# Low-rank weight products over two PSUM banks, and the first hidden tile of the down projection prepared inside the last attention pair

A Trainium2 kernel in raw Bass, reviewed for correctness before it was run.

## The reference

~~~python
import numpy as np
import jax
import jax.numpy as jnp
def _softmax(x, axis=-1):
    return jax.nn.softmax(x, axis=axis)
def _gelu(x):
    return jax.nn.gelu(x, approximate=True)
def _silu(x):
    return jax.nn.silu(x)
def _sigmoid(x):
    return jax.nn.sigmoid(x)
def _layernorm(x, axis=-1, eps=1e-05):
    m = jnp.mean(x, axis=axis, keepdims=True)
    v = jnp.var(x, axis=axis, keepdims=True)
    return (x - m) / jnp.sqrt(v + eps)
def _scatter_add(tgt, idx, src, axis=0):
    return tgt.at[idx].add(src)
def _segment_sum(src, seg, n):
    return jax.ops.segment_sum(src, seg, n)
kernel_name = 'mk_seq_preln_d1_jaxref_r2_746ca2'
def setup_inputs(seed: int=0):
    np.random.seed(seed)
    _w = jnp.asarray
    def _L0_attn_setup():
        import jax, jax.numpy as jnp
        import numpy as np
        B, S, E, H = (2, 1024, 512, 16)
        HD = E // H
        LAMBDA_INIT = 0.8
        EPS = 1e-06
        key = jax.random.key(seed)
        ks = jax.random.split(key, 8)
        return {'x': jax.random.normal(ks[0], (B, S, E), dtype=jnp.float32), 'w_qkv': jax.random.normal(ks[1], (E, 3 * E), dtype=jnp.float32) * E ** (-0.5), 'wo': jax.random.normal(ks[2], (E, E), dtype=jnp.float32) * E ** (-0.5), 'lambda_q1': jax.random.normal(ks[3], (HD,), dtype=jnp.float32) * 0.1, 'lambda_q2': jax.random.normal(ks[4], (HD,), dtype=jnp.float32) * 0.1, 'lambda_k1': jax.random.normal(ks[5], (HD,), dtype=jnp.float32) * 0.1, 'lambda_k2': jax.random.normal(ks[6], (HD,), dtype=jnp.float32) * 0.1, 'norm_w': jnp.ones((H, HD), dtype=jnp.float32)}
    _L0_attn_in = _L0_attn_setup()
    def _L0_ffn_setup():
        import jax, jax.numpy as jnp
        import numpy as np
        def _bitlinear(x, w_latent):
            scale = jax.lax.stop_gradient(jnp.clip(jnp.mean(jnp.abs(w_latent), axis=1, keepdims=True), 1e-05, None))
            tern = jnp.clip(jnp.round(w_latent / scale), -1.0, 1.0)
            w = w_latent + jax.lax.stop_gradient(tern - w_latent)
            return x @ (w * scale).T
        key = jax.random.key(seed)
        ks = jax.random.split(key, 6)
        dim, hidden, rank = (512, 2048, 16)
        B, S = (4, 2048)
        x = jax.random.normal(ks[0], (B, S, dim), dtype=jnp.float32)
        w_fc = 0.02 * jax.random.normal(ks[1], (hidden, dim), dtype=jnp.float32)
        w_proj = 0.02 * jax.random.normal(ks[2], (dim, hidden), dtype=jnp.float32)
        u = 0.02 * jax.random.normal(ks[3], (hidden, rank), dtype=jnp.float32)
        v = 0.02 * jax.random.normal(ks[4], (rank, dim), dtype=jnp.float32)
        fast_b = jax.random.normal(ks[5], (rank, rank), dtype=jnp.float32)
        gate = jnp.float32(0.05)
        return {'x': x, 'fast_b': fast_b, 'w_fc': w_fc, 'w_proj': w_proj, 'u': u, 'v': v, 'gate': gate}
    _L0_ffn_in = _L0_ffn_setup()
    _d = {'L0_attn_x': _L0_attn_in['x'], 'L0_attn_w_qkv': _L0_attn_in['w_qkv'], 'L0_attn_wo': _L0_attn_in['wo'], 'L0_attn_lambda_q1': _L0_attn_in['lambda_q1'], 'L0_attn_lambda_q2': _L0_attn_in['lambda_q2'], 'L0_attn_lambda_k1': _L0_attn_in['lambda_k1'], 'L0_attn_lambda_k2': _L0_attn_in['lambda_k2'], 'L0_attn_norm_w': _L0_attn_in['norm_w'], 'L0_ffn_fast_b': _L0_ffn_in['fast_b'], 'L0_ffn_w_fc': _L0_ffn_in['w_fc'], 'L0_ffn_w_proj': _L0_ffn_in['w_proj'], 'L0_ffn_u': _L0_ffn_in['u'], 'L0_ffn_v': _L0_ffn_in['v'], 'L0_ffn_gate': _L0_ffn_in['gate']}
    _x0 = _d['L0_attn_x']
    _d['L0_attn_x'] = jax.random.normal(jax.random.fold_in(jax.random.key(seed), 1), (8, 1024, 512), dtype=_x0.dtype)
    del _x0
    return _d
def reference(L0_attn_x, L0_attn_w_qkv, L0_attn_wo, L0_attn_lambda_q1, L0_attn_lambda_q2, L0_attn_lambda_k1, L0_attn_lambda_k2, L0_attn_norm_w, L0_ffn_fast_b, L0_ffn_w_fc, L0_ffn_w_proj, L0_ffn_u, L0_ffn_v, L0_ffn_gate):
    def _L0_attn_ref(x, w_qkv, wo, lambda_q1, lambda_q2, lambda_k1, lambda_k2, norm_w):
        import jax, jax.numpy as jnp
        import numpy as np
        B, S, E, H = (2, 1024, 512, 16)
        HD = E // H
        LAMBDA_INIT = 0.8
        EPS = 1e-06
        b, s, e = x.shape
        qkv = x @ w_qkv
        q, k, v = jnp.split(qkv, 3, axis=-1)
        def to_heads(t):
            return t.reshape(b, s, H, HD).transpose(0, 2, 1, 3)
        q, k, v = (to_heads(q), to_heads(k), to_heads(v))
        q1, q2 = jnp.split(q, 2, axis=-1)
        k1, k2 = jnp.split(k, 2, axis=-1)
        scale = 1.0 / jnp.sqrt(jnp.asarray(HD, dtype=x.dtype))
        a1 = jax.nn.softmax(jnp.einsum('bhsd,bhtd->bhst', q1, k1) * scale, axis=-1)
        a2 = jax.nn.softmax(jnp.einsum('bhsd,bhtd->bhst', q2, k2) * scale, axis=-1)
        lam = jnp.exp(jnp.dot(lambda_q1, lambda_k1)) - jnp.exp(jnp.dot(lambda_q2, lambda_k2)) + LAMBDA_INIT
        a = a1 - lam * a2
        out = jnp.einsum('bhst,bhtd->bhsd', a, v)
        rms = jnp.sqrt(jnp.mean(out * out, axis=-1, keepdims=True) + EPS)
        out_n = out / rms * norm_w[None, :, None, :] * (1.0 - LAMBDA_INIT)
        out_cat = out_n.reshape(b, H * s, HD)
        out_final = out_cat.transpose(0, 2, 1).reshape(b, s, e)
        return out_final @ wo
    def _L0_ffn_ref(x, fast_b, w_fc, w_proj, u, v, gate):
        import jax, jax.numpy as jnp
        import numpy as np
        def _bitlinear(x, w_latent):
            scale = jax.lax.stop_gradient(jnp.clip(jnp.mean(jnp.abs(w_latent), axis=1, keepdims=True), 1e-05, None))
            tern = jnp.clip(jnp.round(w_latent / scale), -1.0, 1.0)
            w = w_latent + jax.lax.stop_gradient(tern - w_latent)
            return x @ (w * scale).T
        h = _bitlinear(x, w_fc) + gate * (x @ v.T @ fast_b.T @ u.T)
        r = jnp.maximum(h, 0.0)
        return _bitlinear(r * r, w_proj)
    x = L0_attn_x
    x = x + _L0_attn_ref(_layernorm(x, axis=-1), L0_attn_w_qkv, L0_attn_wo, L0_attn_lambda_q1, L0_attn_lambda_q2, L0_attn_lambda_k1, L0_attn_lambda_k2, L0_attn_norm_w)
    x = x + _L0_ffn_ref(_layernorm(x, axis=-1), L0_ffn_fast_b, L0_ffn_w_fc, L0_ffn_w_proj, L0_ffn_u, L0_ffn_v, L0_ffn_gate)
    return x
_drawn_inputs = setup_inputs
def setup_inputs(seed=0):
    import zlib
    import numpy as np
    out = dict(_drawn_inputs(seed))
    spreads = {'L0_attn_norm_w': (1.0, 0.2)}
    factors = {'L0_attn_lambda_q1': 2.892,
     'L0_attn_lambda_k1': 5.667,
     'L0_attn_lambda_k2': 3.179,
     'L0_ffn_fast_b': 8.0,
     'L0_ffn_u': 8.0,
     'L0_ffn_v': 8.0}
    for name, (base, spread) in spreads.items():
        noise = np.random.default_rng([zlib.crc32(name.encode()), seed]).standard_normal(out[name].shape)
        drawn = base * np.exp(spread * noise) if base else spread * noise
        out[name] = jnp.asarray(drawn.astype(out[name].dtype))
    for name, factor in factors.items():
        out[name] = (out[name] * factor).astype(out[name].dtype)
    return out
~~~

## The kernel before

This version passed the check below.

Parts that the change does not touch are left out, as marked.

~~~python
import numpy as np
import concourse.bass as bass
from concourse import mybir
from contextlib import ExitStack
F32 = mybir.dt.float32
FR = mybir.dt.float32r
BF16 = mybir.dt.bfloat16
I32 = mybir.dt.int32
ALU = mybir.AluOpType
ACT = mybir.ActivationFunctionType
AX = mybir.AxisListType
B, S, E, H, HD = 8, 1024, 512, 16, 32
HID, RANK = 2048, 16
NP = H // 2
G = 16 * NP
SCALE = float(1.0 / np.sqrt(np.float32(HD)))
LAMBDA_INIT = 0.8
SAFE, TINY = 41.0, 2.0 ** -10
RING, NPB = 2, 4
NPAIR = B * NP
NSLOT = 16 * NPAIR
NC = 2 * B
NB2 = B * S // 512
TILES = (0, 4, 1, 5, 2, 6, 3, 7)
PIECES = {0: (0, 0, 6), 1: (0, 6, 12), 2: (1, 0, 8), 3: (1, 8, 12), 4: (2, 0, 6), 5: (2, 6, 12)}
UP_PIECES = {0: ((0, 0, 6),), 1: ((0, 6, 9), (1, 0, 3)), 2: ((1, 3, 9),), 3: ((2, 0, 6),), 4: ((2, 6, 9), (3, 0, 3)),
             5: ((3, 3, 9),)}
TILE_BANK = (6, 7, 6)
ORDER = ((0, 1, 8, 2, 3, 9, 4, 5, 10, 6, 7, 11), (0, 1, 8, 2, 3, 4, 5, 6, 7, 9, 10, 11))
STG = 8
FIRST_TURN = (6, 5)
ROWS = 50
LOWP = NPAIR - NP
UPP = LOWP + 1
NUP = 4 * (NPAIR - UPP)
MAGIC = 12582912.0
UNIT_AT = (7, 9, 11, 12)
TURN_P, SUM_P, PROJ_P = 1, 17, 33
def n_half(gg, c):
    return 2 * gg + c + 1
def n_add(P, j, t):
    return (2 * P + j) * 7 + max(t, 1)
def rows_bank(n, k):
    return 6 + k % 2
def sum_bank(P, j):
    return 6 if j == 0 and P >= UPP else 7
def tile_of(m):
    return 2 * m if m < 4 else 2 * (m - 4) + 1
def kind_of(T):
    C, i = divmod(T, 12)
    return C, ORDER[C % 2][i]
def shift_bank(P):
    return 0 if P else 4
def turned(P):
    return min(12 + P, 4 * NC + 8)
def part_of(P):
    return (P // 4 + 3, P % 4) if P // 4 + 3 < NC + 2 else None
def build(nc, x, wqkv, wo, lq1, lq2, lk1, lk2, norm_w, fast_b, w_fc, w_proj, u, v, gate, out):
    x2d = nc.dram_tensor("x2_scratch", [B * S, E], F32, kind="Internal").ap()
    qsc = nc.dram_tensor("q_scratch", [2, 4, 8, 2, 16, S], F32, kind="Internal").ap()
    ksc = nc.dram_tensor("k_scratch", [2, 4, 8, 2, 16, S], F32, kind="Internal").ap()
    vsc = nc.dram_tensor("v_scratch", [2, NP, 128, 8, 64], F32, kind="Internal").ap()
    rsc = nc.dram_tensor("r_scratch", [NUP, 128, 512], F32, kind="Internal").ap()
    tna = nc.dram_tensor("t_scratch", [4, 128, HID], BF16, kind="Internal").ap()
    ttd = nc.dram_tensor("tt_scratch", [4, 128, 16, 128], BF16, kind="Internal").ap()
    tpd = nc.dram_tensor("tp_scratch", [128, 16, E], BF16, kind="Internal").ap()
    out_rows = out.rearrange("b s e -> (b s) e")
    with ExitStack() as top:
        ps = top.enter_context(nc.psum_tensor("ps", [128, 8, 512], F32))
        def sem(name):
            return top.enter_context(nc.semaphore(name))
        def sbuf(ctx, name, shape, dt=F32):
            return ctx.enter_context(nc.sbuf_tensor(name, shape, dt))
# ... lines 74 to 263 left out
        def gpsimd_program(e):
# ... lines 265 to 298 left out
            for t8 in range(8):
                e.tensor_scalar(fbm[:, t8, :], fba[:], ind[:, t8:t8 + 1], None, ALU.mult).then_inc(s_fbm, 1)
            pool_part_apply(e, LOWP - 1)
            e.wait_ge(s_tile, 24 * B)
            e.memset(vrep[:], 0.0).then_inc(s_pool, 1)
            for i in range(4):
                e.dma_start(tT[:, 4 * i:4 * i + 4, :, :].rearrange("p t k n -> p (t k n)"),
                            ttd[i].rearrange("p t n -> p (t n)")).then_inc(s_tTl[i], 16)
            pool_part_apply(e, LOWP)
            e.wait_ge(s_vtv, 1)
            e.wait_ge(s_w2p, 4)
            pool_load_projection(e, 3)
            for P in range(UPP, LOWP + 4):
                pool_part_apply(e, P)
            e.wait_ge(s_xt, 4 * NC + 8)
            pool_load_projection(e, 2)
            e.wait_ge(s_up, 16)
            pool_load_projection(e, 0)
            pool_load_projection(e, 1)
            e.memset(on1[:], 1.0).then_inc(s_pool, 1)
            for uu in range(7):
                pool_load_up(e, uu)
            for r in range(2):
                e.wait_ge(s_rbs[r], 16 * (NUP // 2))
            e.wait_ge(s_scl, 8 + 6)
            for n in range(4):
                e.tensor_scalar(dg[:, n, :], ident[:], scp[:, 0, n:n + 1], None, ALU.mult).then_inc(s_dg, 1)
            for uu in range(7, NUP):
                pool_load_up(e, uu)
            for rt in range(2):
                add_residual(e, NB2 - 1, rt)
        def n_magnitudes(v):
            return 23 * (v // 8) + 3 * (v % 8) + 2
        def pool_magnitudes(e, v):
            i, a = divmod(v, 8)
# ... lines 334 to 337 left out
            if a:
                e.tensor_tensor(wa[:], wt[:], wa[:], ALU.subtract).then_inc(s_ps, 1)
                e.wait_ge(s_ps, c + 2)
                e.tensor_tensor(wb[:], wb[:], wa[:], ALU.add).then_inc(s_ps, 1)
            else:
                if i:
                    e.wait_ge(s_scl, 8 + i)
                e.tensor_tensor(wb[:], wt[:], wa[:], ALU.subtract).then_inc(s_ps, 1)
        def pool_ternary(e, v):
            i = v // 4
# ... lines 348 to 353 left out
            if v:
                e.wait_ge(s_tu, 16 * (8 + v))
            e.tensor_scalar(tb[:], wp[:], MAGIC, None, ALU.subtract).then_inc(s_tb, 1)
        def pool_load_up(e, uu):
            e.wait_ge(s_rbs[uu % 2], 16 * (uu // 2 + 1))
            if uu >= 4:
                e.wait_ge(s_sb, uu - 3)
            else:
                e.wait_ge(s_sum, 2 * NPAIR - 1)
            e.dma_start(rbl[:, uu % 4, :], rsc[uu]).then_inc(s_rbl[uu % 4], 16)
        def pool_load_projection(e, g):
            e.dma_start(tP[:, 4 * g:4 * g + 4, :].rearrange("p k n -> p (k n)"),
# ... lines 366 to 410 left out
        def sync_load_qk(e, P):
# ... lines 412 to 416 left out
            if P >= RING:
                e.wait_ge(s_sc, n_half(16 * (P - RING) + 15, 1))
                e.wait_ge(s_shift[r], 64 * (P // RING))
            else:
# ... lines 421 to 431 left out
        def sync_load_v(e, P, half):
            b, q = divmod(P, NP)
            r, t0 = P % RING, 4 * half
            V = (2 * b + half) * 4 + 3
# ... lines 436 to 440 left out
        def sync_shift(e, P):
# ... lines 442 to 444 left out
            if P >= RING:
                e.wait_ge(s_sc, n_half(16 * (P - RING) + 15, 1))
            for hh in range(2):
                for c in range(2):
# ... lines 449 to 516 left out
        def sync_rows(e, n):
# ... lines 518 to 522 left out
            else:
                e.wait_ge(s_sc, 2 * NSLOT)
            e.dma_start(x2[(n + 1) % 3][:], x2d[n * 512:(n + 1) * 512, :].rearrange("(t p) e -> p t e", p=128)) \
                .then_inc(s_x2l[(n + 1) % 3], 16)
# ... lines 527 to 658 left out
        def pe_flag(e, b, n):
            bk = 6 if b else 5
            if n == 0:
# ... lines 662 to 664 left out
                else:
                    e.wait_ge(s_xtl, 10)
                e.matmul(ps[0:8, bk, 0:4], ind[:], nmx[:, 24:28], start=True, stop=True).then_inc(s_flp, 1)
            else:
                e.wait_ge(s_flv, 6 * b + 4)
                e.matmul(ps[0:1, bk, 8:9], nfl[0:8, 4:5], ones[0:8, 0:1], start=True, stop=True).then_inc(s_flp, 1)
        def load_flag(e, b):
            e.wait_ge(s_flv, 6 * b + 5)
            return e.value_load(fl[0:1, 0:1], min_val=0, max_val=8)
        def pe_shift(e, flag, P):
            r, base_pe, base_dve, b0 = P % RING, 33 * P, 34 * P, shift_bank(P)
            with e.If(flag > 0):
                e.wait_ge(s_ring[r], 128 * (P // RING + 1))
                if P:
                    e.wait_ge(s_exp, n_half(16 * (P - 1) + 11, 0))
                else:
                    e.wait_ge(s_xtl, 12)
# ... lines 682 to 696 left out
        def pe_score(e, P, k, c):
# ... lines 698 to 701 left out
            if gg:
                e.wait_ge(s_exp, n_half(gg - 1, c))
            elif c == 0:
                e.wait_ge(s_ql, 16)
                e.wait_ge(s_v, 8)
            for hh in range(2):
                rows = slice(64 * hh, 64 * hh + ROWS)
                ins = e.matmul(ps[:, 2 * c + hh, :], kst[rows, r, j, t * 128:(t + 1) * 128],
                               qst[rows, r, j, c * 512:(c + 1) * 512], start=True, stop=True)
            ins.then_inc(s_sc, 1)
        def pe_pv(e, gg):
            P, k = divmod(gg, 16)
            j, t, r, sl = k // 8, k % 8, P % RING, gg % NPB
            e.wait_ge(s_exp, n_half(gg, 1))
            if k == 0:
                e.wait_ge(s_va[r], 16 * (P // RING + 1))
            if k == 4:
                e.wait_ge(s_vb[r], 16 * (P // RING + 1))
            if t == 0:
# ... lines 721 to 724 left out
                if j == 0:
                    e.wait_ge(s_xtl, turned(P))
                elif P:
                    e.wait_ge(s_osq, P)
            for hh in range(2):
                for c in range(2):
                    c4 = 2 * hh + c
                    ins = e.matmul(ps[32 * c4:32 * c4 + 32, 4 + j, :], vst[:, r, t, 32 * hh:32 * hh + 32],
                                   pr[:, sl, c, hh, :], start=(t == 0), stop=(t == 7), skip_group_check=True)
            ins.then_inc(s_pv, 1)
        def pe_sum(e, X, j):
            e.wait_ge(s_add, n_add(X, j, 7))
            if j == 0:
                e.wait_ge(s_rln, 2 * X)
                if 3 * X + 24 < 24 * B:
                    tile_read(e, 3 * X + 25)
                elif X >= UPP:
                    e.wait_ge(s_rb, 4 * (X - UPP) + 3)
            else:
                e.wait_ge(s_rln, 2 * X + 1)
                if X >= 2:
                    e.wait_ge(s_x2v, X - 1)
            for hh in range(2):
                for c in range(2):
                    c4 = 2 * hh + c
                    t = e.matmul(ps[32 * c4:32 * c4 + 32, sum_bank(X, j), :], ones[:],
                                 acc[:, j, (2 * c + hh) * 512:(2 * c + hh + 1) * 512], start=True, stop=True,
                                 skip_group_check=True)
            t.then_inc(s_sum, 1)
        def pe_post(e, X, d):
            if not 0 <= X < NPAIR:
                return
            if d == 3:
                e.wait_ge(s_ot, X + 1)
# ... lines 759 to 761 left out
            if d in (14, 15):
                if d == 14:
                    e.wait_ge(s_otl, X + 1)
                    if X >= NPAIR - 2:
                        e.wait_ge(s_rln, 2 * NPAIR)
                    elif X + 2 >= UPP:
                        e.wait_ge(s_rb, 4 * (X + 2 - UPP) + 4)
                    else:
                        e.wait_ge(s_rln, 2 * X + 5)
                    e.wait_ge(s_wol, 1)
                    if X:
# ... lines 773 to 794 left out
        def pe_early_up(e, P, a, n0, n1):
            uu = 4 * (P - UPP) + a
            n, i = divmod(uu, 16)
            if n0 == 0:
                if a == 0 and P == UPP:
                    e.wait_ge(s_za, 2)
                    e.wait_ge(s_zv, 2)
                    e.wait_ge(s_w2v, 4)
                elif a == 0:
                    e.wait_ge(s_rln, 2 * P - 1)
                    if P == UPP + 4:
                        e.wait_ge(s_za, 4)
                        e.wait_ge(s_zv, 4)
                elif a == 1:
                    e.wait_ge(s_rln, 2 * P)
                else:
                    e.wait_ge(s_rb, uu - 1)
# ... lines 812 to 816 left out
        def pe_late_up(e, n, i):
# ... lines 818 to 826 left out
            pe_up(e, n, i, 4 + uu % 2, 0, 9)
        def pe_down(e, n, i):
            uu = n * 16 + i
            e.wait_ge(s_hl, uu + 1)
            if uu == 0:
                e.wait_ge(s_exp, 2 * NSLOT)
# ... lines 833 to 859 left out
        def pe_low_rank(e, n):
# ... lines 861 to 866 left out
            elif n == 1:
                e.wait_ge(s_rln, 2 * (LOWP + 4) + 1)
            i = 0
            for k in range(4):
# ... lines 871 to 879 left out
                                ident[:])
            t.then_inc(s_utp, 1)
        def pe_low_rank_v(e):
            e.wait_ge(s_w2v, 4)
            e.wait_ge(s_vr, 16 * 4)
            for k in range(4):
                t = e.transpose(ps[:, 6, k * 128:(k + 1) * 128], vrep[:, k * 128:(k + 1) * 128], ident[:])
            t.then_inc(s_vp, 1)
        def pe_low_rank_weights(e, n):
            if n == 0:
                e.wait_ge(s_utv, 1)
                e.wait_ge(s_fbm, 8)
            else:
                e.wait_ge(s_w2v, n)
            for t4 in range(4):
                i = 4 * n + t4
                t = e.matmul(ps[:, 6, t4 * 128:(t4 + 1) * 128], fbm[:, i % 8, :], ut[:, i // 8, :], start=True, stop=True)
            t.then_inc(s_w2p, 1)
        def pe_row_scales(e):
            e.wait_ge(s_pool, 12)
            e.wait_ge(s_dg, 4)
            e.wait_ge(s_rln, 2 * NPAIR - 1)
            e.matmul(ps[:, 6, :], on1[:], dg[:].rearrange("p a n -> p (a n)"), start=True, stop=True).then_inc(s_prp, 1)
        def tensor_program(e):
            e.wait_ge(s_pool, 7)
            for k in range(4):
                pe_turn(e, 0, k, k)
            for T in range(24):
                C, i = divmod(T, 12)
# ... lines 909 to 927 left out
            for P in range(NPAIR):
                q = P % NP
                for d in range(8):
# ... lines 931 to 944 left out
                    if d in PIECES and 3 * P + 24 < 24 * B:
                        a, n0, n1 = PIECES[d]
                        T = 24 + 3 * P + a
                        if n0 == 0:
                            if a == 1:
                                e.wait_ge(s_rln, 2 * P)
                                e.wait_ge(s_flv, 5)
                                e.wait_ge(s_xtl, 12)
# ... lines 953 to 977 left out
                            flag = load_flag(e, P // NP + 1)
                    if d == 6 and part_of(P):
                        pe_part(e, P)
                    pe_posts(e, P, d)
                    if d == 5 and P + 1 < NPAIR:
                        pe_shift(e, flag, P + 1)
                    pe_score(e, P, k + 1, 1)
                    if gg + 2 < NSLOT:
                        pe_score(e, (gg + 2) // 16, (gg + 2) % 16, 0)
            pe_pv(e, NSLOT - 3)
            pe_pv(e, NSLOT - 2)
            pe_pv(e, NSLOT - 1)
            pe_sum(e, NPAIR - 1, 1)
            for n in range(NB2):
                for i in range(16):
                    if 16 * n + i >= NUP:
                        pe_late_up(e, n, i)
                    if n == NB2 - 1 and i >= 14:
                        if i == 15:
                            pe_down(e, n, 13)
                            pe_down(e, n, 14)
                    elif i:
                        pe_down(e, n, i - 1)
                    elif n:
                        pe_down(e, n - 1, 15)
                    if n == 0 and i == 8:
                        pe_row_scales(e)
                    if n == 0 and i in (3, 10):
                        pe_post(e, NPAIR - 2 + i // 10, 14)
                        pe_post(e, NPAIR - 2 + i // 10, 15)
                    if n == 0 and i == 4:
                        pe_post(e, NPAIR - 1, 3)
                    if 1 <= n < NB2 - 1:
                        if i in (10, 12):
                            for k in range(i - 10, i - 8):
                                pe_turn_rows(e, n + 1, k)
                        if i == 14:
                            pe_low_rank(e, n + 1)
            pe_down(e, NB2 - 1, 15)
        def act_ln(e, C, mv_, ln_, rs_):
            e.wait_ge(s_lnv, 16 * C + 8)
# ... lines 1019 to 1021 left out
        def act_turn(e, C, k, bk):
            e.wait_ge(s_xt, 4 * C + k + 1)
            if C >= 2 and k == 0:
                e.wait_ge(s_tile, 12 * (C - 1))
            e.activation(xhi(C)[:, k, :], ps[:, bk, :], ACT.Copy).then_inc(s_xth, 1)
        def act_part_ln(e, w):
            e.wait_ge(s_pnv, 8 * w + 5)
# ... lines 1029 to 1031 left out
        def act_part(e, P):
# ... lines 1033 to 1036 left out
            e.activation(xhi(C)[:, :, st * 128:(st + 1) * 128], ps[:, 4, :].rearrange("p (k n) -> p k n", k=4),
                         ACT.Copy).then_inc(s_xth, 1)
        def act_tile(e, T, bk):
            C, i = kind_of(T)
            e.wait_ge(s_tile, T + 1)
            if i < 8:
                Q = C * 8 + i
# ... lines 1044 to 1052 left out
                elif Q == 17:
                    e.wait_ge(s_vsg[1], 16 * 4)
                e.activation(stage(Q)[:, 0, :], ps[:, bk, :], ACT.Copy).then_inc(s_qh, 1)
            else:
                V = 4 * C + i - 8
                if V >= 2 and V != 7:
                    e.wait_ge(s_vsg[V % 2], 16 * (V // 2))
                e.activation(stage_v(V), ps[:, bk, :], ACT.Copy, scale=TINY).then_inc(s_v, 1)
        def act_exp(e, P, k, c):
            gg = 16 * P + k
            sl = gg % NPB
            e.wait_ge(s_sc, n_half(gg, c))
            if c == 0:
                if gg >= NPB:
# ... lines 1067 to 1069 left out
                else:
                    for slot in range(2 * gg, 2 * gg + 2):
                        Q = STG + (slot + 2) % STG
# ... lines 1073 to 1075 left out
        def act_sum_ln(e, X, j):
            e.wait_ge(s_sum, 2 * X + j + 1)
            if X:
                e.wait_ge(s_ot, X)
            e.activation(rl[:, j, :], ps[:, sum_bank(X, j), :], ACT.Ln, scale=TINY).then_inc(s_rln, 1)
        def act_sum_exp(e, X, j):
            e.wait_ge(s_rln, 2 * X + j + 1)
            e.activation(rl[:, j, :], rl[:, j, :], ACT.Exp, scale=-1.0).then_inc(s_rex, 1)
        def act_post(e, X, d, half):
# ... lines 1085 to 1089 left out
            if d == 4 and half == 0:
# ... lines 1091 to 1093 left out
                else:
                    e.wait_ge(s_lamv, 7)
                e.activation(on[:], ps[:, 5, :], ACT.Copy).then_inc(s_raw, 1)
            if d == 4 and half == 1:
                if X:
                    e.wait_ge(s_ssq, X)
                else:
                    e.wait_ge(s_tna[2], 16)
                e.activation(sq[:], ps[:, 5, :], ACT.Square).then_inc(s_osq, 1)
            if d == 6 and half == 1:
                e.wait_ge(s_ssq, X + 1)
# ... lines 1105 to 1109 left out
            if d == 8 and half == 1:
# ... lines 1111 to 1113 left out
                else:
                    e.wait_ge(s_tna[3], 16)
                e.activation(oth[:], on[:].rearrange("p (k n) -> p k n", k=4), ACT.Copy).then_inc(s_oth, 1)
        def act_posts(e, P, d, half):
            for a in range(3, 0, -1):
# ... lines 1119 to 1121 left out
            if i:
                e.wait_ge(s_abs, i)
            for a in range(4):
                col, cs = 4 * i + a, slice(a * 512, a * 512 + 512)
                t = e.activation(junk[:, cs], wf[i][:, cs], ACT.Abs, accum_out=scf[:, 3, col:col + 1])
            t.then_inc(s_abs, 1)
        def act_ternary(e, i):
            e.wait_ge(s_rnd, i + 1)
            e.wait_ge(s_abs, i + 1)
            e.activation(tt[i][:], wf[i][:], ACT.Sign, bias=magic).then_inc(s_tern, 1)
        def act_low_rank_weights(e, n):
            e.wait_ge(s_w2p, n + 1)
            e.activation(w2s[:, n * 512:(n + 1) * 512], ps[:, 6, :], ACT.Copy).then_inc(s_w2a, 1)
        def act_low_rank_v(e):
            e.wait_ge(s_vp, 1)
            vps = ps[:, 6, :].rearrange("p (k n) -> p k n", k=4)
            e.activation(vth[:, :, 0:96], vps[:, :, 0:96], ACT.Copy)
            e.activation(vtl[:, :, 96:128], vps[:, :, 96:128], ACT.Copy).then_inc(s_vta, 1)
        def act_early_relu(e, P, a):
            uu = 4 * (P - UPP) + a
            e.wait_ge(s_up, uu + 1)
            if uu >= 2:
                e.wait_ge(s_rbs[uu % 2], 16 * (uu // 2))
            else:
                e.wait_ge(s_vsg[uu], 16 * 2 * NC)
            e.activation(rbs[:, uu % 2, :], ps[:, 6 + a % 2, :], ACT.Relu, scale=scf[:, 0, uu % 16:uu % 16 + 1]) \
                .then_inc(s_rb, 1)
        def act_turn_rows(e, n, k):
            e.wait_ge(s_yt, 4 * (n - 2) + k + 1)
            if n >= 4 and k == 0:
                e.wait_ge(s_up, 16 * (n - 1))
            e.activation(yh[:, n % 2, k, :], ps[:, rows_bank(n, k), :], ACT.Copy).then_inc(s_yh, 1)
        def act_low_rank(e, n):
            e.wait_ge(s_zp, n + 1)
            if n >= 2:
                e.wait_ge(s_up, 16 * (n - 1))
            e.activation(zt[0:64, n % 2, :], ps[0:64, 6, :], ACT.Copy).then_inc(s_za, 1)
            if n:
                e.wait_ge(s_zv, 2 * n)
            e.activation(zq[64:96, :], ps[64:96, 6, :], ACT.Copy).then_inc(s_za, 1)
        def scalar_program(e):
            e.preload_act_table_set("natural_log_exp_and_others")
            e.wait_ge(s_pool, 4)
            act_ln(e, 0, mv, ln_t, rs)
            for k in range(4):
                e.wait_ge(s_w[k], 16)
                e.activation(wqh[:, k, :], wst[:, k, :], ACT.Copy).then_inc(s_wh, 1)
            for k in range(4):
                act_turn(e, 0, k, k)
            for T in range(24):
# ... lines 1172 to 1187 left out
                if T == 22:
                    e.wait_ge(s_wo, 16)
                    for r in range(2):
                        e.wait_ge(s_tna[r], 16)
                    e.activation(woh[:], wos, ACT.Copy).then_inc(s_woh, 1)
            for P in range(NPAIR):
                w, more = P // 4, 3 * P + 24 < 24 * B
                for d in range(8):
# ... lines 1196 to 1206 left out
                        act_tile(e, 24 + 3 * P + d // 2, TILE_BANK[d // 2])
                    if d == 6 and part_of(P):
                        act_part(e, P)
                    if P == LOWP and 2 <= d < 6:
                        act_low_rank_weights(e, d - 2)
                    if P == LOWP and d == 6:
                        act_low_rank_v(e)
                    if d == 7 and P in (LOWP, LOWP + 4):
                        act_low_rank(e, (P - LOWP) // 4)
                    if P >= UPP and d in (1, 2, 4, 5):
                        act_early_relu(e, P, (1, 2, 4, 5).index(d))
                    act_posts(e, P, d, 1)
                    act_exp(e, P, k + 1, 1)
            for n in range(NB2):
                for i in range(16):
                    uu = n * 16 + i
                    if uu >= NUP:
                        e.wait_ge(s_up, uu + 1)
                        if uu >= NUP + 2:
                            e.wait_ge(s_sb, uu - 1)
                        e.activation(rb[:, uu % 2, :], ps[:, 4 + uu % 2, :], ACT.Relu, scale=scf[:, 0, i:i + 1]) \
                            .then_inc(s_rb, 1)
                    else:
                        e.wait_ge(s_rbl[uu % 4], 16 * (uu // 4 + 1))
                        if uu >= 2:
                            e.wait_ge(s_hl, uu - 1)
                        e.activation(sb2[uu % 2][:], rbl[:, uu % 4, :], ACT.Square).then_inc(s_sb, 1)
                    e.wait_ge(s_sb, uu + 1)
                    if uu >= 3:
                        wait_down(e, uu - 3)
                    e.activation(hh_[:, uu % 3, :], sb2[uu % 2][:], ACT.Copy).then_inc(s_hh, 1)
                    if uu == 0:
                        act_post(e, NPAIR - 2, 8, 1)
                    if uu == 1:
                        act_post(e, NPAIR - 1, 1, 0)
                    if uu == 6:
                        act_post(e, NPAIR - 1, 4, 0)
                        act_post(e, NPAIR - 1, 4, 1)
                    if uu == 7:
                        act_post(e, NPAIR - 1, 6, 1)
                    if uu == 8:
                        act_post(e, NPAIR - 1, 8, 1)
                    if uu == 11:
                        act_ln(e, 3, mv2, ln2, rs2)
                    if 1 <= n < NB2 - 1:
                        if i == 6 and n > 1:
                            act_ln(e, 3 + n - 1, mv2, ln2, rs2)
                        if i in (10, 12):
                            for k in range(i - 10, i - 8):
                                act_turn_rows(e, n + 1, k)
                        if i == 14:
                            act_low_rank(e, n + 1)
        def wait_down(e, uu):
            n, i = divmod(uu, 16)
            if i == 15:
                e.wait_ge(s_dfin, 4 * n + 4)
            else:
                e.wait_ge(s_dn, 15 * n + i + 1)
        def dve_stats(e, C, i, xin_, st_):
            e.bn_stats(st_[:, i, :], xin_[:, i, :]).then_inc(s_lnv, 1)
        def dve_gather(e, C, st_, mv_):
            for i in range(4):
                e.wait_ge(s_lnv, 16 * C + i + 1)
                e.bn_aggr(mv_[:, i, :], st_[:, i, :]).then_inc(s_lnv, 1)
        def dve_newton(e, C, mv_, ln_, rs_):
# ... lines 1272 to 1304 left out
        def dve_turn(e, C, k, bk):
            e.wait_ge(s_xth, 4 * C + k + 1)
            e.tensor_tensor(xlo(C)[:, k, :], ps[:, bk, :], xhi(C)[:, k, :], ALU.subtract).then_inc(s_xtl, 1)
        def dve_part_stats(e, P):
            C, st = P // 4 + 3, P % 4
# ... lines 1310 to 1332 left out
        def dve_turn_part(e, P):
# ... lines 1334 to 1336 left out
            e.tensor_tensor(xlo(C)[:, :, cols], ps[:, 4, :].rearrange("p (k n) -> p k n", k=4), xhi(C)[:, :, cols],
                            ALU.subtract).then_inc(s_xtl, 1)
        def dve_low(e, T, bk):
            C, i = kind_of(T)
            if i < 8:
                Q = C * 8 + i
                e.wait_ge(s_qh, Q + 1)
                e.tensor_tensor(stage(Q)[:, 1, :], ps[:, bk, :], stage(Q)[:, 0, :], ALU.subtract).then_inc(s_ql, 1)
        def dve_bound(e, T):
            C, i = kind_of(T)
# ... lines 1347 to 1372 left out
        def dve_shift(e, flag, P):
            base_pe, base_dve, b0 = 33 * P, 34 * P, shift_bank(P)
            with e.If(flag > 0):
# ... lines 1376 to 1385 left out
                e.scalar_tensor_tensor(out=mh[:, 1, :], in0=ps[0:32, b0, 0:128], scalar=-1.0, in1=mh[:, 0, :], op0=ALU.mult,
                                       op1=ALU.subtract).then_inc(s_gdve, 1)
            with e.Else():
                e.sem_inc(s_gdve, 34)
        def dve_add(e, P, k):
# ... lines 1391 to 1393 left out
            sl = gg % NPB
            e.wait_ge(s_exp, n_half(gg, 1))
            new = pr[:, sl].rearrange("p c h n -> p (c h n)")
            if t == 1:
# ... lines 1398 to 1450 left out
        def dve_ternary(e, i):
            cols = slice(4 * i, 4 * i + 4)
            e.wait_ge(s_abs, i + 1)
            e.tensor_scalar(scf[:, 0, cols], scf[:, 3, cols], 1.0 / E, 1e-5, ALU.mult, ALU.max).then_inc(s_scl, 1)
            e.wait_ge(s_scl, 2 * i + 1)
            e.reciprocal(scf[:, 1, cols], scf[:, 0, cols]).then_inc(s_scl, 1)
            e.wait_ge(s_scl, 2 * i + 2)
            for a in range(4):
# ... lines 1459 to 1467 left out
            e.wait_ge(s_scl, 8 + 5)
            e.reciprocal(scp[:, 1, :], scp[:, 0, :]).then_inc(s_scl, 1)
        def dve_low_rank_u(e):
            e.wait_ge(s_scl, 8)
            e.wait_ge(s_small, 16 * 5)
            e.tensor_scalar(scf[:, 2, :], scf[:, 1, :], gatec, None, ALU.mult).then_inc(s_lru, 1)
            e.wait_ge(s_lru, 1)
            e.wait_ge(s_u, 16)
            e.tensor_tensor(us[:], us[:], scf[:, 2, :].unsqueeze(2).broadcast_to([128, 16, RANK]), ALU.mult).then_inc(s_us, 1)
        def dve_low_rank_weights(e, n):
            e.wait_ge(s_w2a, n + 1)
            rw, cols = slice(32, 64), slice(n * 512, (n + 1) * 512)
            e.tensor_tensor(w2s[rw, cols], ps[rw, 6, :], w2s[rw, cols], ALU.subtract).then_inc(s_w2v, 1)
        def dve_low_rank_v(e):
            e.wait_ge(s_vta, 1)
            low = slice(96, 128)
            e.tensor_tensor(vth[:, :, low], ps[:, 6, :].rearrange("p (k n) -> p k n", k=4)[:, :, low], vtl[:, :, low],
                            ALU.subtract).then_inc(s_vtv, 1)
        def vector_program(e):
            e.memset(ones[:], 1.0).then_inc(s_cst, 1)
            e.memset(mx[:], 0.0).then_inc(s_cst, 1)
            for n in range(5):
                dve_ln_step(e, 0, n)
            for n in range(6, 11):
                dve_ln_step(e, 0, n)
            for k in range(4):
                e.wait_ge(s_wh, k + 1)
                e.tensor_tensor(wql[:, k, 0:2 * E], wst[:, k, 0:2 * E], wqh[:, k, 0:2 * E], ALU.subtract).then_inc(s_wl, 1)
                dve_turn(e, 0, k, k)
            for k in range(4):
                e.tensor_tensor(wql[:, k, 2 * E:3 * E], wst[:, k, 2 * E:3 * E], wqh[:, k, 2 * E:3 * E], ALU.subtract) \
                    .then_inc(s_wl, 1)
            for T in range(24):
# ... lines 1501 to 1511 left out
                if T == 6:
                    e.wait_ge(s_lame, 1)
                    e.tensor_tensor(dt_[:, 4:5], dt_[:, 3:4], dt_[:, 2:3], ALU.subtract).then_inc(s_lamv, 1)
                    e.wait_ge(s_lamv, 5)
                    e.tensor_scalar(neglam, dt_[:, 4:5], -LAMBDA_INIT, None, ALU.add).then_inc(s_lamv, 1)
# ... lines 1517 to 1532 left out
            e.wait_ge(s_woh, 1)
            e.tensor_tensor(wol[:], wos, woh[:], ALU.subtract).then_inc(s_wol, 1)
            for P in range(NPAIR):
                w, q, more = P // 4, P % NP, 3 * P + 24 < 24 * B
                for d in range(8):
                    for half in range(2):
# ... lines 1539 to 1564 left out
                        if P == LOWP and (d, half) == (1, 0):
                            e.wait_ge(s_utp, 1)
                            stored(e, 8 * NC - 2)
                            stored(e, 8 * NC - 1)
                            e.tensor_copy(ut[:].rearrange("p g n -> p (g n)"), ps[:, 6, 0:256]).then_inc(s_utv, 1)
                        if P == LOWP and 2 <= d < 6 and half == 1:
                            dve_low_rank_weights(e, d - 2)
                        if P == LOWP and (d, half) == (6, 1):
                            dve_low_rank_v(e)
                        if P in (LOWP, LOWP + 4) and (d, half) == (7, 1):
                            dve_low_rank(e, (P - LOWP) // 4)
                        dve_add(e, P, 2 * d + half)
                        if q == NP - 1 and P + 1 < NPAIR and (d, half) == (4, 0):
                            flag = load_flag(e, P // NP + 1)
                        if P + 1 < NPAIR and (d, half) == (5, 0):
                            dve_shift(e, flag, P + 1)
            for n in range(NB2):
                for i in range(16):
                    uu = n * 16 + i
                    if uu >= NUP:
                        e.wait_ge(s_rb, uu + 1)
                        e.wait_ge(s_hh, uu - 1)
                        e.tensor_tensor(sb2[uu % 2][:], rb[:, uu % 2, :], rb[:, uu % 2, :], ALU.mult).then_inc(s_sb, 1)
                    if i == 0 and n:
                        for rt in range(2):
                            dve_finish(e, n - 1, rt)
                    e.wait_ge(s_hh, uu + 1)
                    e.tensor_tensor(hl_[:, uu % 3, :], sb2[uu % 2][:], hh_[:, uu % 3, :], ALU.subtract) \
                        .then_inc(s_hl, 1)
                    if uu == 0:
                        dve_post(e, NPAIR - 2, 9, 1)
                    if uu == 1:
                        dve_post(e, NPAIR - 1, 1, 0)
                    if uu == 9:
                        e.wait_ge(s_prp, 1)
                        e.tensor_copy(prow[:], ps[:, 6, :]).then_inc(s_prow, 1)
                    if uu == 6:
                        dve_post(e, NPAIR - 1, 5, 1)
                        dve_post(e, NPAIR - 2, 15, 2)
                    if uu == 7:
                        dve_post(e, NPAIR - 1, 7, 1)
# ... lines 1606 to 1619 left out
                        if i >= 5 and n > 1:
                            for s in range(3 * (i - 5), min(3 * (i - 5) + 3, 11)):
                                dve_ln_step(e, 3 + n - 1, s)
                        if i in (10, 12):
                            for k in range(i - 10, i - 8):
                                dve_turn_rows(e, n + 1, k)
                        if i == 14:
                            dve_low_rank(e, n + 1)
            for rt in range(4):
                dve_finish(e, NB2 - 1, rt)
            for rt in range(2, 4):
                add_residual(e, NB2 - 1, rt)
        def dve_turn_rows(e, n, k):
            e.wait_ge(s_yh, 4 * (n - 2) + k + 1)
            e.tensor_tensor(yl[:, n % 2, k, :], ps[:, rows_bank(n, k), :], yh[:, n % 2, k, :], ALU.subtract).then_inc(s_yl, 1)
        def dve_low_rank(e, n):
            e.wait_ge(s_za, 2 * (n + 1))
            e.tensor_tensor(zt[64:96, n % 2, :], ps[64:96, 6, :], zq[64:96, :], ALU.subtract).then_inc(s_zv, 1)
            e.tensor_copy(zt[96:128, n % 2, :], ps[96:128, 6, :]).then_inc(s_zv, 1)
        def dve_finish(e, n, rt):
            e.wait_ge(s_dfin, 4 * n + rt + 1)
            if n:
                e.wait_ge(s_out[rt], 16 * n)
            else:
                e.wait_ge(s_owo, NPAIR)
# ... lines 1645 to 1657 left out
_INS = ['L0_attn_x', 'L0_attn_w_qkv', 'L0_attn_wo', 'L0_attn_lambda_q1', 'L0_attn_lambda_q2', 'L0_attn_lambda_k1',
        'L0_attn_lambda_k2', 'L0_attn_norm_w', 'L0_ffn_fast_b', 'L0_ffn_w_fc', 'L0_ffn_w_proj', 'L0_ffn_u', 'L0_ffn_v',
        'L0_ffn_gate']
_OUTS = [((B, S, E), 'float32')]
def kernel(**inputs):
# ... lines 1663 to 1668 left out
    for name in _INS:
        a = _np.ascontiguousarray(inputs[name])
        arrays[f"in_{name}_dram"] = a
        args.append(nc.dram_tensor(f"in_{name}_dram", a.shape, _mybir.dt.from_np(a.dtype), kind="ExternalInput").ap())
    for i, (shape, dtype) in enumerate(_OUTS):
        dt = _mybir.dt.from_np(_np.dtype(dtype))
        args.append(nc.dram_tensor(f"out_{i}_dram", shape, dt, kind="ExternalOutput").ap())
# ... lines 1676 to 1680 left out
~~~

## The change

The change shortens two serial stretches. The four low-rank weight products stop queueing on one PSUM bank: product 1 goes to bank 7 through `rank_bank`, so its matmuls can overlap the evacuation of product 0. At the end of attention, the square and high part of hidden tile 0 move into the last pair on ScalarE. Its low part moves to GpSimd, and its down projection is issued before the last softmax sum, so the tensor engine has work while the other engines drain.

~~~diff
--- before.py
+++ after.py
@@ -39,8 +39,10 @@
 def n_half(gg, c):
     return 2 * gg + c + 1
 def n_add(P, j, t):
     return (2 * P + j) * 7 + max(t, 1)
+def rank_bank(n):
+    return 7 if n == 1 else 6
 def rows_bank(n, k):
     return 6 + k % 2
 def sum_bank(P, j):
     return 6 if j == 0 and P >= UPP else 7
@@ -315,9 +317,12 @@
             e.wait_ge(s_up, 16)
             pool_load_projection(e, 0)
             pool_load_projection(e, 1)
             e.memset(on1[:], 1.0).then_inc(s_pool, 1)
-            for uu in range(7):
+            for uu in range(4):
+                pool_load_up(e, uu)
+            hidden_low(e, 0)
+            for uu in range(4, 7):
                 pool_load_up(e, uu)
             for r in range(2):
                 e.wait_ge(s_rbs[r], 16 * (NUP // 2))
             e.wait_ge(s_scl, 8 + 6)
@@ -739,8 +744,10 @@
                 if 3 * X + 24 < 24 * B:
                     tile_read(e, 3 * X + 25)
                 elif X >= UPP:
                     e.wait_ge(s_rb, 4 * (X - UPP) + 3)
+                else:
+                    e.wait_ge(s_w2v, 2)
             else:
                 e.wait_ge(s_rln, 2 * X + 1)
                 if X >= 2:
                     e.wait_ge(s_x2v, X - 1)
@@ -888,13 +895,15 @@
         def pe_low_rank_weights(e, n):
             if n == 0:
                 e.wait_ge(s_utv, 1)
                 e.wait_ge(s_fbm, 8)
-            else:
-                e.wait_ge(s_w2v, n)
+            elif n == 1:
+                e.wait_ge(s_rln, 2 * LOWP)
+            else:
+                e.wait_ge(s_w2v, 2 * n - 3)
             for t4 in range(4):
                 i = 4 * n + t4
-                t = e.matmul(ps[:, 6, t4 * 128:(t4 + 1) * 128], fbm[:, i % 8, :], ut[:, i // 8, :], start=True, stop=True)
+                t = e.matmul(ps[:, rank_bank(n), t4 * 128:(t4 + 1) * 128], fbm[:, i % 8, :], ut[:, i // 8, :], start=True, stop=True)
             t.then_inc(s_w2p, 1)
         def pe_row_scales(e):
             e.wait_ge(s_pool, 12)
             e.wait_ge(s_dg, 4)
@@ -986,8 +995,9 @@
                         pe_score(e, (gg + 2) // 16, (gg + 2) % 16, 0)
             pe_pv(e, NSLOT - 3)
             pe_pv(e, NSLOT - 2)
             pe_pv(e, NSLOT - 1)
+            pe_down(e, 0, 0)
             pe_sum(e, NPAIR - 1, 1)
             for n in range(NB2):
                 for i in range(16):
                     if 16 * n + i >= NUP:
@@ -995,11 +1005,11 @@
                     if n == NB2 - 1 and i >= 14:
                         if i == 15:
                             pe_down(e, n, 13)
                             pe_down(e, n, 14)
-                    elif i:
+                    elif i > 1 or n and i:
                         pe_down(e, n, i - 1)
-                    elif n:
+                    elif n and not i:
                         pe_down(e, n - 1, 15)
                     if n == 0 and i == 8:
                         pe_row_scales(e)
                     if n == 0 and i in (3, 10):
@@ -1130,9 +1140,9 @@
             e.wait_ge(s_abs, i + 1)
             e.activation(tt[i][:], wf[i][:], ACT.Sign, bias=magic).then_inc(s_tern, 1)
         def act_low_rank_weights(e, n):
             e.wait_ge(s_w2p, n + 1)
-            e.activation(w2s[:, n * 512:(n + 1) * 512], ps[:, 6, :], ACT.Copy).then_inc(s_w2a, 1)
+            e.activation(w2s[:, n * 512:(n + 1) * 512], ps[:, rank_bank(n), :], ACT.Copy).then_inc(s_w2a, 1)
         def act_low_rank_v(e):
             e.wait_ge(s_vp, 1)
             vps = ps[:, 6, :].rearrange("p (k n) -> p k n", k=4)
             e.activation(vth[:, :, 0:96], vps[:, :, 0:96], ACT.Copy)
@@ -1215,8 +1225,11 @@
                         act_low_rank(e, (P - LOWP) // 4)
                     if P >= UPP and d in (1, 2, 4, 5):
                         act_early_relu(e, P, (1, 2, 4, 5).index(d))
                     act_posts(e, P, d, 1)
+                    if (P, d) == (NPAIR - 1, 7):
+                        act_early_square(e, 0)
+                        act_high(e, 0)
                     act_exp(e, P, k + 1, 1)
             for n in range(NB2):
                 for i in range(16):
                     uu = n * 16 + i
@@ -1225,17 +1238,12 @@
                         if uu >= NUP + 2:
                             e.wait_ge(s_sb, uu - 1)
                         e.activation(rb[:, uu % 2, :], ps[:, 4 + uu % 2, :], ACT.Relu, scale=scf[:, 0, i:i + 1]) \
                             .then_inc(s_rb, 1)
-                    else:
-                        e.wait_ge(s_rbl[uu % 4], 16 * (uu // 4 + 1))
-                        if uu >= 2:
-                            e.wait_ge(s_hl, uu - 1)
-                        e.activation(sb2[uu % 2][:], rbl[:, uu % 4, :], ACT.Square).then_inc(s_sb, 1)
-                    e.wait_ge(s_sb, uu + 1)
-                    if uu >= 3:
-                        wait_down(e, uu - 3)
-                    e.activation(hh_[:, uu % 3, :], sb2[uu % 2][:], ACT.Copy).then_inc(s_hh, 1)
+                    elif uu:
+                        act_early_square(e, uu)
+                    if uu:
+                        act_high(e, uu)
                     if uu == 0:
                         act_post(e, NPAIR - 2, 8, 1)
                     if uu == 1:
                         act_post(e, NPAIR - 1, 1, 0)
@@ -1255,8 +1263,20 @@
                             for k in range(i - 10, i - 8):
                                 act_turn_rows(e, n + 1, k)
                         if i == 14:
                             act_low_rank(e, n + 1)
+        def act_early_square(e, uu):
+            e.wait_ge(s_rbl[uu % 4], 16 * (uu // 4 + 1))
+            if uu >= 2:
+                e.wait_ge(s_hl, uu - 1)
+            else:
+                e.wait_ge(s_sc, n_half(16 * (NPAIR - 2) + 15, 1))
+            e.activation(sb2[uu % 2][:], rbl[:, uu % 4, :], ACT.Square).then_inc(s_sb, 1)
+        def act_high(e, uu):
+            e.wait_ge(s_sb, uu + 1)
+            if uu >= 3:
+                wait_down(e, uu - 3)
+            e.activation(hh_[:, uu % 3, :], sb2[uu % 2][:], ACT.Copy).then_inc(s_hh, 1)
         def wait_down(e, uu):
             n, i = divmod(uu, 16)
             if i == 15:
                 e.wait_ge(s_dfin, 4 * n + 4)
@@ -1476,9 +1496,9 @@
             e.tensor_tensor(us[:], us[:], scf[:, 2, :].unsqueeze(2).broadcast_to([128, 16, RANK]), ALU.mult).then_inc(s_us, 1)
         def dve_low_rank_weights(e, n):
             e.wait_ge(s_w2a, n + 1)
             rw, cols = slice(32, 64), slice(n * 512, (n + 1) * 512)
-            e.tensor_tensor(w2s[rw, cols], ps[rw, 6, :], w2s[rw, cols], ALU.subtract).then_inc(s_w2v, 1)
+            e.tensor_tensor(w2s[rw, cols], ps[rw, rank_bank(n), :], w2s[rw, cols], ALU.subtract).then_inc(s_w2v, 1)
         def dve_low_rank_v(e):
             e.wait_ge(s_vta, 1)
             low = slice(96, 128)
             e.tensor_tensor(vth[:, :, low], ps[:, 6, :].rearrange("p (k n) -> p k n", k=4)[:, :, low], vtl[:, :, low],
@@ -1587,11 +1607,10 @@
                         e.tensor_tensor(sb2[uu % 2][:], rb[:, uu % 2, :], rb[:, uu % 2, :], ALU.mult).then_inc(s_sb, 1)
                     if i == 0 and n:
                         for rt in range(2):
                             dve_finish(e, n - 1, rt)
-                    e.wait_ge(s_hh, uu + 1)
-                    e.tensor_tensor(hl_[:, uu % 3, :], sb2[uu % 2][:], hh_[:, uu % 3, :], ALU.subtract) \
-                        .then_inc(s_hl, 1)
+                    if uu:
+                        hidden_low(e, uu)
                     if uu == 0:
                         dve_post(e, NPAIR - 2, 9, 1)
                     if uu == 1:
                         dve_post(e, NPAIR - 1, 1, 0)
@@ -1628,8 +1647,11 @@
             for rt in range(4):
                 dve_finish(e, NB2 - 1, rt)
             for rt in range(2, 4):
                 add_residual(e, NB2 - 1, rt)
+        def hidden_low(e, uu):
+            e.wait_ge(s_hh, uu + 1)
+            e.tensor_tensor(hl_[:, uu % 3, :], sb2[uu % 2][:], hh_[:, uu % 3, :], ALU.subtract).then_inc(s_hl, 1)
         def dve_turn_rows(e, n, k):
             e.wait_ge(s_yh, 4 * (n - 2) + k + 1)
             e.tensor_tensor(yl[:, n % 2, k, :], ps[:, rows_bank(n, k), :], yh[:, n % 2, k, :], ALU.subtract).then_inc(s_yl, 1)
         def dve_low_rank(e, n):
~~~

## The check

The check is the build for the chip, then a run in the instruction-level simulator with its race detector on. The run must end, and the outputs must be finite and agree with the reference within bounds. The ways it can end:

A. it passes
B. a data race: two accesses to the same memory (SBUF, PSUM or DRAM) that nothing orders, a PSUM bank conflict among them
C. a semaphore race: a wait that different increments can meet, or an increment or clear that is not ordered with a wait and can change what the wait sees
D. deadlock or hang: instructions wait on each other for ever, whether the build finds the cycle, the simulator stops, or the run times out
E. NaN or inf turns up in an output or on the way
F. wrong values: finite, but they differ from the reference by more than the check allows
G. a read of memory that was never written or still holds another tile's data, or an access out of bounds
H. the build refuses the kernel: no space, an operand or instruction that the hardware rules do not allow, or a check of the builder such as low-precision accumulation
I. the chip stops the program with an error

## The review, before the run

**Low-rank products.**
- With `LOWP` = 56 and `UPP` = 57, products 0, 2 and 3 use bank 6 and product 1 uses bank 7.
- Product 2 waits for `s_w2v` ≥ 1, so product 0 has been read. Product 3 waits for 3, so product 2 has been read. DVE alone raises `s_w2v`, in order, and each DVE read follows the ScalarE read through `s_w2a`.
- Product 1 waits for `s_rln` ≥ 112, the Ln of sum (55, 1), the last earlier reader of bank 7. That sum's matmul had itself waited for `s_x2v`.
- The next bank 7 writer is `pe_sum(56, 0)`. The new `else` is reached only for X = 56 and waits for `s_w2v` ≥ 2. DVE issues that increment at (d, half) = (3, 1), just before add k = 7, which the same sum already needs. This adds no cycle.
- `pe_low_rank_v` and the first early up still wait for `s_w2v` ≥ 4. Both readers use `rank_bank(n)`.

**Down-projection trips.** `pe_down(0, 0)` is issued once, before the loop. The new conditions skip (0, 0) and (0, 1), give `pe_down(0, i-1)` from i = 2, and leave n ≥ 1 as it was. `s_dn` counts hold. Its `s_exp` ≥ 2·NSLOT wait protects the score banks.

**Progress.** Tile 0 runs from sum (63, 0) through the Pool load, ScalarE square and high part, Pool low part, to PE. None of these steps needs `pe_sum(63, 1)`, so there is no deadlock. Pool's loads 4 to 6 need `s_sb` ≥ 1 to 3. By their own waits those squares need loads 0 to 2, the `s_sc` count and `s_hl` ≥ 1.

**Buffers.** The early square waits until the scores of pair 62 are done, apparently because `sb2` shares storage with that ring slot. `rbl` keeps its wait on sum (63, 0). The storage of `hh_` and `hl_` is not shown; any overlap with data of pair 63 would be a new hazard. GpSimd touches only SBUF in `hidden_low`, so its lack of PSUM access is no obstacle.

**Least trusted: `s_hl`.** Previously every increment came from DVE, in order, so `s_hl` ≥ 1 meant that tile 0 was done. Now `hidden_low(e, 0)` runs on Pool and `hidden_low(e, 1)` on DVE, both ending in `.then_inc(s_hl, 1)`.

What orders the two:
- Pool's waits for `s_hh` ≥ 1. DVE's waits for `s_hh` ≥ 2.
- `act_high(1)` needs only `s_sb` ≥ 2 from square 1.
- Square 1 needs `s_rbl[1]`, whose load Pool issued before its subtraction, and `s_sc`. For uu < 2 there is no `s_hl` wait.
- DVE's intervening `dve_post(NPAIR - 2, 9, 1)` belongs to the attention chain. As far as the shown code goes, it does not depend on Pool's subtraction.
- The Ln of sum (63, 1), which would follow `pe_down(0, 0)`, appears to sit in `act_post(NPAIR - 1, 1, 0)`, after `act_high(1)`.

No path leads from Pool's increment to DVE's. If Pool is slow, DVE's increment for tile 1 can be the one that makes `s_hl` equal 1.

At least two waits are then ambiguous. `pe_down(0, 0)` waits for `s_hl` ≥ 1 and could read `hl_[:, 0]` before Pool has written it. `act_early_square(2)` waits for `s_hl` ≥ 1 and could overwrite `sb2[0]` while Pool reads it.

In likely timing Pool wins, so values would come out right. A detector working from ordering rather than timing should still object. By contrast, the existing `s_sb` handover from ScalarE to DVE at tile 28 is ordered: DVE first waits for `s_rb` ≥ 29, which ScalarE raises after square 27. The new handover has no such link.

**Numerics.** The same arithmetic is done, with one subtraction on another engine.

Chances: A 14%, B 10%, C 67%, D 3%, E 1%, F 2%, G 1%, H 2%, I 0%.

Forecast: C

## The result

The version failed with a semaphore race.

~~~text
SemaphoreRace: DVE (I-50522) increments semaphore 245:s_hl from 1 to 2 and is not ordered after PE (I-24266)'s wait for it >= 1, which can be met by Pool (I-53131) (incremented it to 1) and also by this update: on hardware the wait may pass after either.
~~~

## The repair

A later version passed the same check. Against the failing version:

~~~diff
--- before.py
+++ after.py
@@ -1602,18 +1602,20 @@
                 for i in range(16):
                     uu = n * 16 + i
                     if uu >= NUP:
                         e.wait_ge(s_rb, uu + 1)
                         e.wait_ge(s_hh, uu - 1)
                         e.tensor_tensor(sb2[uu % 2][:], rb[:, uu % 2, :], rb[:, uu % 2, :], ALU.mult).then_inc(s_sb, 1)
                     if i == 0 and n:
                         for rt in range(2):
                             dve_finish(e, n - 1, rt)
+                    if uu == 1:
+                        e.wait_ge(s_hl, 1)
                     if uu:
                         hidden_low(e, uu)
                     if uu == 0:
                         dve_post(e, NPAIR - 2, 9, 1)
                     if uu == 1:
                         dve_post(e, NPAIR - 1, 1, 0)
                     if uu == 9:
                         e.wait_ge(s_prp, 1)
                         e.tensor_copy(prow[:], ps[:, 6, :]).then_inc(s_prow, 1)
~~~

## Why

**The fault.** The change gave `s_hl` a second incrementing engine and added nothing to order the two engines. Before it, DVE wrote the low part of every hidden tile in its loop. Each subtraction ended in `.then_inc(s_hl, 1)`, so one in-order queue raised the count and `s_hl` ≥ 1 could only mean that tile 0 was done.

In the failing version GpSimd calls `hidden_low(e, 0)` after its first four `pool_load_up` calls. DVE, under `if uu:`, starts with `hidden_low(e, 1)`. Both calls reach the same increment.

**How the message arises.** The wait for one is the one in `pe_down(e, 0, 0)`: `e.wait_ge(s_hl, uu + 1)` with uu = 0. The Pool increment is `hidden_low(e, 0)`. The DVE increment from 1 to 2 is DVE's first, hence tile 1.

What each increment needs, from the printed lines:
- Pool's subtraction waits for `s_hh` ≥ 1, raised by `act_high(e, 0)`.
- DVE's waits for `s_hh` ≥ 2, raised by `act_high(e, 1)`. That needs `s_sb` ≥ 2, and square 1 needs its `s_rbl[1]` load and the `s_sc` count.
- Pool issued that load before its subtraction. The load shows nothing about the subtraction having finished.
- For uu = 1, `act_early_square` takes the `else` branch, so it does not wait on `s_hl`.

In the simulated order Pool came first and DVE second, hence "from 1 to 2". Nothing forces that order. With DVE first, the count is 1 while tile 0's low part is unwritten, and PE's wait passes all the same. The tool says this: the wait "can be met by Pool (I-53131) (incremented it to 1) and also by this update".

`act_early_square(e, 2)` also waits for `s_hl` ≥ 1 before it overwrites `sb2[0]`, which Pool's subtraction reads. By the code it has the same ambiguity. The message printed names only PE's wait.

**The repair.** Its two added lines are
`if uu == 1:` and `e.wait_ge(s_hl, 1)`, placed before `hidden_low(e, 1)` on DVE.

At that point DVE has not incremented `s_hl`, so only Pool can meet this wait. DVE's first increment is now always the second one. A count of 1 or more therefore implies that Pool's subtraction has finished, for PE's wait and for ScalarE's alike.

This cures the fault. The repair does not make DVE wait for PE; it removes the state in which DVE's increment alone could satisfy PE. The price is that DVE may stall there until Pool is done.

**What is not involved.** The repair leaves alone `rank_bank`, the new `else` with `e.wait_ge(s_w2v, 2)` in `pe_sum`, the changed waits in `pe_low_rank_weights`, the early square and high part, and the earlier `pe_down(e, 0, 0)`. The later version passed with all of them, so none of them had to change for the check to pass.

**What the evidence does not settle.** No run shows the values that an early pass of the wait would give. A separate semaphore for Pool's tile should also separate the two producers, but that is not run.

## On a chip

By the code the harm would be real: if DVE's increment landed first, PE could multiply `hl_[:, 0]` before Pool had written it, and ScalarE could overwrite `sb2[0]` while Pool was still reading it. The Trainium skill's GPSIMD page puts two-input elementwise work at about half VectorE's speed, and its SBUF page says a VectorE instruction with two SBUF inputs can block a GpSimd read, so Pool's subtraction can be the slower of the two. ScalarE raises tile 0's `s_hh` count before tile 1's, so the usual timing may hide the fault; no chip run is shown.

## The review in hindsight

The review was right in letter and in cause. The deciding step was to ask what a count of 1 means once two queues raise it: "If Pool is slow, DVE's increment for tile 1 can be the one that makes `s_hl` equal 1." It traced DVE's increment back through `s_hh`, `s_sb`, `s_rbl[1]` and `s_sc`, noted that Pool issued the load before its subtraction, and found no path from Pool's increment to DVE's.

It named `pe_down(0, 0)`, the wait the tool reported. It also set the fault against the `s_sb` handover from ScalarE to DVE, where a wait on `s_rb` supplies the missing link; a wait on DVE is what the repair added.

It also judged the bank changes, the down-projection trips and progress to be safe, and the later version passed with those lines unchanged. The review shows no real flaw.

## What to carry to other kernels

When one trip of a loop moves to another engine, list every semaphore that trip increments and check whether the remaining trips still increment it from the old engine. Where the increments are not ordered among themselves, a threshold may be met by another producer than the one meant; a favourable order in the simulator does not supply the missing order. Where two engines must share a counter, one way is to make the second wait for the first's count before its own first increment, as the repair did here; every wait on that counter still has to be checked. A DMA issued earlier on the same queue as an instruction does not show that the instruction has finished.
